# A change to a kernel

A Trainium2 kernel in raw Bass. Each change is traced through the code before it is run; then its result is given, and at the end why.

## The inputs

From the reference program:

~~~python
kernel_name = 'mk_conv_attn_hybrid_d2_conv_nhwc128_r2_4745e6'
~~~

The reference program's inputs, by name, type and shape:

~~~text
x: float32 [8, 32, 32, 64]
L0_conv_kernel: float32 [3, 3, 64, 64]
L0_conv_bias: float32 [64]
L0_conv_offset_w: float32 [3, 3, 64, 18]
L0_conv_offset_b: float32 [18]
L1_attn_Wq: float32 [64, 64]
L1_attn_bq: float32 [64]
L1_attn_Wk: float32 [64, 64]
L1_attn_bk: float32 [64]
L1_attn_Wv: float32 [64, 64]
L1_attn_bv: float32 [64]
L1_ffn_gate_w: float32 [32, 64]
L1_ffn_gate_b: float32 [32]
L1_ffn_weight1: float32 [32, 65, 256]
L1_ffn_weight2: float32 [32, 257, 64]
~~~

## The kernel

This version passes the check below. Parts that the changes do not touch are left out, as marked.

~~~python
from contextlib import ExitStack
import numpy as np
import concourse.bass as bass
from concourse import mybir
F32 = mybir.dt.float32
BF16 = mybir.dt.bfloat16
I32 = mybir.dt.int32
ALU = mybir.AluOpType
ACT = mybir.ActivationFunctionType
AX = mybir.AxisListType
B, H, W, C = 8, 32, 32, 64
T = H * W
P = 128
NT = T // P
BR = P // W
K = 3
NCH = NT + 1
HALO = 3
PR = 38
OCH = 2 * K * K
HB = 512
E, HID, TOP = 32, 256, 8
GI = P // E
NG = B // GI
LIMIT = 2.0
# ... lines 26 to 31 stand in the diff
PIECES = T // PW
REACH = 5
WQ, WK, WV = 0, P, 2 * P
VW = C + 1
WCOLS = WV + 2 * VW
def constants():
    p = np.arange(P)
    r, w = p // W, p % W
    ident = np.eye(P)
# ... lines 41 to 44 left out
    half = np.full((P, NT), -0.5)
# ... lines 46 to 55 left out
    at, cols = {"early": sum(parts[n].shape[1] for n in ("ident", "same", "diff", "half"))}, 0
    for n, a in parts.items():
        at[n] = (cols, cols + a.shape[1])
# ... lines 59 to 64 left out
def build(nc, dram, out):
    table, at = constants()
    x_blk = dram["x"].rearrange("b (t r) w c -> b (r w) t c", r=BR)
    near = nc.dram_tensor("near", (B, PIECES, K * K, KINDS * PW), F32, kind="Internal").ap()
    images = nc.dram_tensor("images", (B, C, T), F32, kind="Internal").ap()
    shifts = nc.dram_tensor("shifts", (B, P, 2 * P), F32, kind="Internal").ap()
    with ExitStack() as ctx:
        def sb(name, shape, dt=F32):
            return ctx.enter_context(nc.sbuf_tensor(name, shape, dt))
        def sem(name):
            return ctx.enter_context(nc.semaphore(name))
        const = sb("const", [P, table.shape[1]])
        def cst(name):
            return const[:, at[name][0]:at[name][1]]
        tok = sb("tok", [P, B, NT, C])
        wrow = sb("wrow", [P, 2, WCOLS])
        gate = sb("gate", [P, E + 1])
        s_past = sem("s_past")
        psum = ctx.enter_context(nc.psum_tensor("psum", [P, 8, HB], F32))
        ln2 = sb("ln2", [P, B, NT, C])
        logit_rows = sb("logits", [P, NG, T])
        logits = [logit_rows[:, g, :] for g in range(NG)]
        pm = sb("pm", [P, NG, T])
        with ExitStack() as conv:
            def csb(name, shape, dt=F32):
                return conv.enter_context(nc.sbuf_tensor(name, shape, dt))
            def csem(name):
                return conv.enter_context(nc.semaphore(name))
            img = csb("img", [P, 2, PR, W])
            flag = csb("flag", [1, 1], I32)
            kern = csb("kern", [P, K, K * C])
# ... lines 96 to 112 stand in the diff
        self.near, self.images, self.shifts, self.x_blk, self.s_past = near, images, shifts, x_blk, s_past
# ... lines 114 to 117 left out
        self.tents = sb("tents", [P, 2, KINDS * PW])
# ... lines 119 to 121 left out
        self.mx = sb("mx", [P, B + 1])
# ... lines 123 to 151 left out
    def tents_kept(self, eng, b):
        eng.wait_ge(self.s_near, 16 * 8 * (b + 1))
# ... lines 154 to 163 left out
        src = self.psum[C * h:C * h + C, self.bank(b), :].rearrange("c (q n) -> c q n", n=P)
# ... lines 165 to 200 left out
        pool.tensor_tensor(gs[:, 4:5], gs[:, 3:4], self.cst("half")[0:C, 0:1], ALU.pow).then_inc(self.s["rstd"], 1)
# ... lines 202 to 204 left out
        img, ow_pair, ow_last = self.img, self.ow_pair, self.ow_last
# ... lines 206 to 253 left out
    def largest_in_row(self, pe):
        pe.wait_ge(self.s["m1"], 1)
        pe.transpose(self.psum[0:1, 0, 0:P], self.mx[:, B:B + 1], self.cst("ident")).then_inc(self.s["m2"], 1)
    def largest_shift(self, dve):
        dve.wait_ge(self.s["m2"], 1)
        dve.tensor_reduce(self.mrow[:, 0:1], self.psum[0:1, 0, 0:P].rearrange("p (j c) -> p j c", c=32)[:, :, 0:K * K],
                          AX.XY, ALU.max).then_inc(self.s["m3"], 1)
# ... lines 261 to 267 stand in the diff
    KX = K * W
    NG4 = B * PIECES
    STG, RING, ZRING = 3, 4, 3
    RROWS = RING * BR
    DIAG = (RROWS + 1) * W
    WN = K * REACH * RROWS * W
    with ExitStack() as ctx:
        def sb(name, shape, dt=F32):
            return ctx.enter_context(nc.sbuf_tensor(name, shape, dt))
        def sem(name):
            return ctx.enter_context(nc.semaphore(name))
        stage = sb("stage", [P, STG, K, KINDS, PW])
        wring = sb("wring", [P, WN + DIAG])
        zring = sb("zring", [P, ZRING, BR, K * C])
        conv_sb = sb("conv_sb", [P, 2 * HB])
        exact = sb("exact", [P, 3, P], BF16)
        norm_tmp = sb("norm_tmp", [P, 2, NT, C])
        norm = Norm(sb, sem, cst, "an", norm_tmp, s_past)
        norm2 = Norm(sb, sem, cst, "rn", norm_tmp, s_past)
        u = sb("u", [P, 2, NT, C])
        keys = sb("keys", [P, HB])
# ... lines 289 to 293 left out
        prob = sb("prob", [P, 2, T])
        pT = sb("pT", [P, DEEP, T])
        oT = sb("oT", [P, HB])
# ... lines 297 to 308 left out
        late = (kern[:, :, :].rearrange("p a b -> p (a b)"), kbias[:, :], wrow[:, :, :].rearrange("p a b -> p (a b)"),
                gate[:, :])
        s_ones, s_exact, s_less, s_amm, s_asb = (sem(f"c_{n}") for n in ("ones", "exact", "less", "amm", "asb"))
# ... lines 312 to 318 stand in the diff
        slow_x = flat_stage[:, 0:XN]
        xpart = slow_x.rearrange("p (t x k q) -> p t x k q", t=NT, x=K, k=K)
        wt = zring.rearrange("p s r f -> p (s r f)")[:, 0:K * P].rearrange("p (x q) -> p x q", x=K)
# ... lines 322 to 326 left out
        pieces = [(slice(0, 2), slice(c, c + 1)) for c in range(NCH)]
        pieces += [(slice(2, 3), slice(c, min(c + 2, NCH))) for c in range(0, NCH, 2)]
        NP = len(pieces)
        def alone(a):
            return isinstance(a, int) and a == B - 1
# ... lines 332 to 457 left out
        def stands(at, name, n):
            return at.get(name, -1) == n
# ... lines 460 to 480 left out
        def load_flag(eng):
            return eng.value_load(flag[0:1, 0:1], min_val=0, max_val=1)
        def alive(b):
            return not isinstance(b, int) or 0 <= b < B
# ... lines 485 to 487 left out
        def image(a):
            return a % B
# ... lines 490 to 499 left out
        def pool_norm(pool, a, before):
            pool.wait_ge(s["ln2"], before)
            norm.gpsimd(pool, tok[:, image(a)], u[:, a % 2, :, 1:], a, s["ln"], s["pv"],
                        ONE + max(a - 1, 0) * (NT // 2), 1)
        def pool_norm2(pool, a, before):
# ... lines 505 to 514 stand in the diff
            dx = stage[0:KX, q % STG, :, 0, :]
            if step == 0:
                act.wait_ge(s_stage[q % STG], K * 16 * (q // STG + 1))
                act.activation(dx, dx, ACT.Abs, bias=cst("negx")[0:KX, 0:1]).then_inc(f["abs"], 1)
# ... lines 519 to 570 left out
        def act_turn(act, b):
            at, late, past = turn_tables(ACT_TURN, ACT_LAST, ACT_LATE, b)
            for n in range(at["n"]):
# ... lines 574 to 595 left out
                if b == B and stands(at, "choice", n):
                    choice.exponentials(act)
        def dve_attention(dve, a, n, at):
            if stands(at, "sum", n):
# ... lines 600 to 612 stand in the diff
                dve.tensor_copy(asked[:, 1, :], psum[:, 1, :]).then_inc(s["k_sb"], 1)
            t = which(at, "max", n)
            if t is not None:
                dve.wait_ge(s["sc"], ONE + a * NT + t + 1)
                dve.tensor_reduce(negmax[:, t:t + 1], wide(t, a), AX.XY, ALU.max, negate=True).then_inc(s["mx"], 1)
            if stands(at, "share", n):
                weighted = psum[:, 6:8, 0:NT // 2 * VW].rearrange("p k (i f) -> p k i f", f=VW)
                share = rsum[:, :].rearrange("p (k i) -> p k i", k=2)
# ... lines 621 to 623 left out
                dve.tensor_tensor(att[:, :, :].rearrange("p (k i) f -> p k i f", k=2), weighted[:, :, :, 0:C],
                                  share.unsqueeze(3).to_broadcast([P, 2, NT // 2, C]), ALU.mult).then_inc(s["at"], 1)
            if stands(at, "x2", n):
                dve.wait_ge(s["at"], ONE + a + 1)
                dve.tensor_tensor(tok[:, image(a)], tok[:, image(a)], att[:, :, :], ALU.add).then_inc(s["x2"], 1)
# ... lines 629 to 641 stand in the diff
            rows = wring[0:KX, 0:WN].rearrange("p (k d r) -> p k d r", k=K, d=REACH)
            place = slice(q % RING * PW, (q % RING + 1) * PW)
# ... lines 644 to 650 left out
        def dve_turn(dve, b):
# ... lines 652 to 838 left out
        def pe_turn(pe, b):
            touched = set()
            at, late, past = turn_tables(PE_TURN, PE_LAST, PE_LATE, b)
            for n in range(at["n"]):
# ... lines 843 to 861 left out
                if stands(at, "back", n) and alive(b - 1):
                    conv_back(pe, b - 1)
                if alive(b - 2):
# ... lines 865 to 876 stand in the diff
            sync.wait_ge(s_again, 16 * (B + 1))
            for b in range(B):
                sync.wait_ge(s["g_x1"], ONE + b)
                sync.dma_start(prep.rows(0), images[b].rearrange("c (h w) -> c h w", w=W)).then_inc(s["g_img"], 16)
# ... lines 881 to 886 stand in the diff
                pool.wait_ge(s["g_offs"], ONE + b + 1)
# ... lines 888 to 896 left out
        def act_again(act):
# ... lines 898 to 929 left out
        def dve_again(dve):
# ... lines 931 to 964 left out
                    dve_attention(dve, a, n, DVE_TURN)
# ... lines 966 to 971 stand in the diff
                pe.wait_ge(s["g_img"], ONE + b * 48 + 48)
# ... lines 973 to 1002 left out
                for q in range(4):
                    ins = pe.transpose(psum[:, 3, q * P:(q + 1) * P], conv_sb[:, q * P:(q + 1) * P], ident)
                ins.then_inc(s["g_xo"], 1)
            pe.wait_ge(s["g_x1"], ONE + B)
# ... lines 1007 to 1015 stand in the diff
                again(eng)
        with nc.Block() as block:
            @block.sync
            def _(sync):
                for b in range(2):
                    prep.load(sync, b)
                for name, dst in zip(late_names, late):
                    sync.dma_start(dst, dram[name]).then_inc(s_late, 16)
                for b in range(2, B):
                    prep.load(sync, b)
                for x in starts[0::3]:
                    sync.sem_inc(x, ONE)
                prep.second_half(sync, 0)
                prep.second_half(sync, 1)
                for q in range(NG4 + 4 * PIECES):
                    b, p = divmod(q, PIECES)
                    if p == 0 and b < B:
                        prep.keep_tents(sync, b)
                    if q < NG4:
                        load_piece(sync, q)
                    if p == 4 and 1 <= b and b + 1 < B:
                        prep.second_half(sync, b + 1)
# ... lines 1038 to 1044 stand in the diff
                pool.wait_ge(prep.s["pad0"], 1)
                pool.memset(u[:, :, :, 0:1], 1.0).then_inc(s_ones, 1)
                for x in starts[1::3]:
                    pool.sem_inc(x, ONE)
                pool.wait_ge(s_ones, 1)
# ... lines 1050 to 1058 stand in the diff
                act.dma_start(const[:, early:], dram["const"][:, early:]).then_inc(s_rest, 16)
                for name, dst in zip(soon_names, soon):
                    act.dma_start(dst, dram[name]).then_inc(s_rest, 16)
                act.wait_ge(prep.s["pad0"], 1)
                for b in range(2):
                    prep.keep_raw(act, b, 0)
                act.wait_ge(s_rest, 16 * (1 + len(soon)))
                act.wait_ge(s_late, 16 * len(late))
                prep.leave(act, 0)
                for step in range(2):
                    prep.tent(act, 0, step)
                for q in range(2):
                    keep_rows(act, q)
                for q in range(3):
                    column_tents(act, q, 0)
# ... lines 1074 to 1082 stand in the diff
                    dve.sem_inc(x, ONE)
                dve.wait_ge(prep.s["pad0"], 1)
                for b in range(2):
                    prep.keep_raw(dve, b, 1)
                    prep.statistics(dve, b)
                    prep.scales(dve, b)
                dve.wait_ge(s_rest, 16 * (1 + len(soon)))
                dve.tensor_copy(exact[:, 0, :], ident).then_inc(s_exact, 1)
                dve.tensor_copy(exact[:, 1, :], mask).then_inc(s_exact, 1)
                dve.memset(exact[:, 2, :], NEG).then_inc(s_exact, 1)
                dve.wait_ge(s_late, 16 * len(late))
                dve.tensor_tensor(wrow[:, 0, :], wrow[:, 0, :], wrow[:, 1, :], ALU.subtract).then_inc(s_less, 1)
                prep.distances(dve, 0)
# ... lines 1096 to 1104 stand in the diff
                prep.to_channels(pe, 0)
                prep.group_sums(pe, 0)
                prep.to_channels(pe, 1)
                pe.wait_ge(s_rest, 16 * (1 + len(soon)))
                pe.wait_ge(s_late, 16 * len(late))
                prep.group_sums(pe, 1)
                pe.wait_ge(prep.s["gcp"], 1)
                prep.offsets(pe, 0)
                pe.wait_ge(s_exact, 3)
                pe.wait_ge(s_ones, 1)
                pe.wait_ge(prep.s["off_sb"], 1)
                for q in range(2):
                    if q > 0:
                        pe.wait_ge(f["z_sb"], q)
                    mix_rows(pe, q)
                pe.wait_ge(s_less, 1)
# ... lines 1121 to 1129 stand in the diff
        self.small = sb(tag + "_small", [P, 3, NT])
        self.half = cst("half")
        self.s_past = s_past
        (self.s_sum, self.s_mean, self.s_xc, self.s_sq, self.s_var, self.s_eps,
         self.s_rstd) = (sem(f"{tag}_{n}") for n in ("sum", "mean", "xc", "sq", "var", "eps", "rstd"))
    def sums(self, dve, src, b):
        small = self.small
        dve.tensor_reduce(small[:, 0, :], src, AX.X, ALU.add).then_inc(self.s_sum, 1)
        dve.wait_ge(self.s_sum, b + 1)
        dve.tensor_scalar(small[:, 0, :], small[:, 0, :], -1.0 / C, None, ALU.mult).then_inc(self.s_mean, 1)
    def squares(self, dve, b):
# ... lines 1141 to 1146 stand in the diff
            return x.unsqueeze(2).to_broadcast([P, NT, n])
        pool.wait_ge(self.s_mean, b + 1)
        pool.wait_ge(done, ONE + b)
        pool.sem_inc(self.s_past, 1)
        pool.tensor_tensor(xc, src, spread(small[:, 0, :]), ALU.add).then_inc(self.s_xc, 1)
# ... lines 1152 to 1156 left out
        pool.wait_ge(self.s_eps, b + 1)
        pool.tensor_tensor(small[:, 2, :], small[:, 2, :], self.half, ALU.pow).then_inc(self.s_rstd, 1)
        pool.wait_ge(self.s_rstd, b + 1)
        pool.wait_ge(free, uses)
        pool.tensor_tensor(dst, xc[:, :, skip:], spread(small[:, 2, :], C - skip), ALU.mult).then_inc(done, 1)
# ... lines 1162 to 1364 stand in the diff
    kp = np.zeros((P, K, K * C), np.float32)
    for k, half in ((0, 0), (1, C), (2, 0)):
# ... lines 1367 to 1373 left out
    kbias = np.tile(f["L0_conv_bias"], 2).reshape(P, 1)
    lower = np.concatenate([f["L0_conv_bias"], np.zeros(C, np.float32)]).reshape(P, 1)
    wrow = np.zeros((P, 2, WCOLS), np.float32)
    for at, w, bias in ((WQ, f["L1_attn_Wq"], f["L1_attn_bq"]), (WK, f["L1_attn_Wk"], f["L1_attn_bk"])):
# ... lines 1378 to 1383 left out
    for h in range(2):
        cols = slice(WV + VW * h, WV + VW * h + C)
        wrow[C * h, 0, cols] = f["L1_attn_bv"]
        wrow[C * h, 0, WV + VW * h + C] = 1.0
        wrow[C * h + 1:C * h + C, 0, cols] = f["L1_attn_Wv"][1:]
# ... lines 1389 to 1400 stand in the diff
        "ow_pair": ow[0:2].reshape(P, K, 32),
# ... lines 1402 to 1407 left out
        "gate": np.concatenate([np.tile(f["L1_ffn_gate_w"].T, (2, 1)),
                                np.tile(f["L1_ffn_gate_b"], P // E)[:, None]], 1),
# ... lines 1410 to 1416 stand in the diff
    from concourse.bass_utils import run_bass_kernel_spmd
    nc = bacc.Bacc("TRN2", target_bir_lowering=False, num_devices=1)
    arrays = {f"in_{k}": np.ascontiguousarray(v) for k, v in lay_out(inputs).items()}
    dram = {k[3:]: nc.dram_tensor(k, a.shape, F32, kind="ExternalInput").ap() for k, a in arrays.items()}
# ... lines 1421 to 1423 left out
~~~

## The check

Each version is built for the chip and then run in the instruction-level simulator with its race detector on. The run must end, and the outputs must be finite and agree with the reference within bounds. A version can fail by a data race, a semaphore race, a deadlock, NaN or inf, wrong values, a read of memory that it has not written, or a refusal by the build. The simulator fills memory that was never written with NaN and refuses most reads of bytes that still belong to an earlier tile.

## Change 1, to the kernel above

~~~diff
--- before.py
+++ after.py
@@ -26,6 +26,7 @@
 WIN = 2 * BR
 GN_EPS, LN_EPS = 1e-5, 1e-5
 NEG = -2.0 ** 43
+LOWEST = -2.0 ** 127
 ONE = 1
 KINDS = 6
 PW = BR * W
@@ -96,17 +97,7 @@
             kbias = csb("kbias", [P, 2])
             prep = Offsets(csb, csem, cst, psum, tok, img, flag, near, images, shifts, x_blk, s_past)
             convolve_and_attend(nc, dram, cst, const, at, psum, tok, x_blk, prep, near, images, shifts, img, flag, kern,
-                                kbias, wrow, gate, ln2, logits, pm, s_past)
-        w1 = sb("w1", [C + 1, E, HID])
-        w2 = sb("w2", [P, 2, E, C])
-        b2 = sb("b2", [P, E * E // P, C])
-        pick = sb("pick", [P, NG, P + E - P // E])
-        s_w = sem("s_w")
-        lhs = sb("lhs", [C + 1, E, E])
-        route(nc, dram, cst, psum, ln2, logits, pm, lhs, w1, w2, b2, pick, s_w, s_past)
-        expert_out = sb("expert_out", [P, NG, GI, C])
-        mlp(nc, cst, psum, w1, w2, b2, pick, s_w, lhs, expert_out)
-        combine(nc, psum, tok, pm, expert_out, out)
+                                kbias, wrow, gate, ln2, logits, pm, s_past, out)
 class Offsets:
     def __init__(self, sb, sem, cst, psum, tok, img, flag, near, images, shifts, x_blk, s_past):
         self.cst, self.psum, self.tok, self.img, self.flag = cst, psum, tok, img, flag
@@ -261,7 +252,7 @@
         dve.wait_ge(self.s["m3"], 1)
         dve.tensor_scalar(self.flag[:, :], self.mrow[:, 0:1], LIMIT, None, ALU.is_ge).then_inc(self.s["m4"], 1)
 def convolve_and_attend(nc, dram, cst, const, at, psum, tok, x_blk, prep, near, images, shifts, img, flag, kern, kbias, wrow,
-                        gate, ln2, logits, pm, s_past):
+                        gate, ln2, logits, pm, s_past, out):
     ident, mask, fold = cst("ident"), cst("mask"), cst("fold")
     DEEP = 4
     XN = NT * K * K * W
@@ -312,7 +303,11 @@
         f = {n: sem("f_" + n) for n in "img abs tx w_ok z_mm z_sb mm conv_ok xo".split()}
         s_stage = [sem(f"f_stage{n}") for n in range(STG)]
         flat_stage = stage.rearrange("p s k n q -> p (s k n q)")
-        choice = Choice(sb, sem, "r0", logits[0], pm[:, 0, :], [flat_stage[:, n * T:(n + 1) * T] for n in range(3)])
+        flat_zring = zring.rearrange("p s r f -> p (s r f)")
+        flat_img = img.rearrange("p n r w -> p (n r w)")
+        choice = Choice(sb, sem, "r0", logits[0], pm[:, 0, :], [flat_zring[:, n * T:(n + 1) * T] for n in range(2)])
+        choice1 = Choice(sb, sem, "r1", logits[1], pm[:, 1, :], [flat_img[:, n * T:(n + 1) * T] for n in range(2)])
+        norm_late = conv_sb.rearrange("p (n t c) -> p n t c", n=2, t=NT)
         kp = flat_stage[:, XN:XN + K * K * C].rearrange("p (k f) -> p k f", k=K)
         off = prob[:, 0, 0:NT * OCH].rearrange("p (t o) -> p t o", t=NT)
         mix = wring[:, 0:K * NCH * K * C].rearrange("p (k c f) -> p k c f", k=K, c=NCH)
@@ -505,10 +500,12 @@
             pool.wait_ge(s["ln"], before)
             norm2.gpsimd(pool, tok[:, image(a)], ln2[:, image(a)], a, s["ln2"], s["xt2"], ONE + a)
         def pool_turn(pool, b):
-            if alive(b - 1):
+            if alive(b - 1) and b < B:
                 pool_norm(pool, b - 1, ONE + max(b - 2, 0))
-            if alive(b - 2):
-                pool_norm2(pool, b - 2, ONE + min(b, B))
+            if b == B:
+                norm.root(pool, B - 1)
+            if alive(b - 2) and b <= B:
+                pool_norm2(pool, b - 2, ONE + min(b, B - 1))
             if alive(b) and alive(b + 2):
                 prep.normalise(pool, b + 2)
         def column_tents(act, q, step):
@@ -600,13 +597,18 @@
                 dve.wait_ge(s["x1"], ONE + a + 1)
                 dve.sem_inc(s_past, 1)
                 norm.sums(dve, tok[:, image(a)], a)
-            if stands(at, "squares", n):
+                if alone(a):
+                    norm.vector(dve, norm_late, tok[:, image(a)], u[:, a % 2, :, 1:], a, s["ln"], s["pv"],
+                                ONE + (a - 1) * (NT // 2), 1)
+            if stands(at, "squares", n) and not alone(a):
                 norm.squares(dve, a)
             if stands(at, "sum2", n):
                 dve.wait_ge(s["x2"], ONE + a + 1)
                 dve.sem_inc(s_past, 1)
                 norm2.sums(dve, tok[:, image(a)], a)
-            if stands(at, "squares2", n):
+                if alone(a):
+                    norm2.vector(dve, norm_late, tok[:, image(a)], ln2[:, image(a)], a, s["ln2"], s["xt2"], ONE + a)
+            if stands(at, "squares2", n) and not alone(a):
                 norm2.squares(dve, a)
             if stands(at, "query", n):
                 dve.wait_ge(s["qk"], ONE + a + 1)
@@ -629,13 +631,14 @@
         def dve_choice(dve, step, run=0):
             if step == 0:
                 dve.wait_ge(s["lg_sb"], ONE + run * B + GI)
-                choice.largest(dve)
+                dve.wait_ge(f["mm"], 2 * PIECES * B)
+                choice.largest(dve, run)
             if step == 1:
-                choice.probabilities(dve, run)
+                choice.mark(dve, run)
             if step == 2:
-                choice.top_values(dve, run)
+                choice.taken(dve, run)
             if step == 3:
-                choice.mark(dve, run)
+                choice.share(dve, run)
             if step == 4:
                 choice.keep(dve, run)
         def weights(dve, q, ky):
@@ -865,12 +868,16 @@
                     pe_attention(pe, b - 2, n + past, late)
                 if alive(b - 1):
                     pe_attention(pe, b - 1, n, at)
+        def load_experts(sync):
+            for name, dst in (("w1", w1), ("w2", w2), ("b2", b2), ("pick", pick)):
+                sync.dma_start(dst, dram[name]).then_inc(s_w, 16)
         def fast_path_over(eng):
             eng.wait_ge(s["lg_sb"], ONE + B)
             eng.wait_ge(s["ln2"], ONE + B)
             eng.wait_ge(choice.s_tk, 1)
         def sync_again(sync):
             fast_path_over(sync)
+            sync.wait_ge(s_w, 16 * 4)
             for b in range(B):
                 sync.dma_start(tok[:, b, :, :], x_blk[b]).then_inc(s_again, 16)
             sync.dma_start(kp, dram["kp"]).then_inc(s_again, 16)
@@ -881,6 +888,9 @@
                 sync.dma_start(img[C:P, 0, HALO - 1:HALO - 1 + H, :],
                                images[b].rearrange("c (h w) -> c h w", w=W)).then_inc(s["g_img"], 16)
                 sync.dma_start(prep.offT[:, :, :], shifts[b].rearrange("p (h q) -> p h q", h=2)).then_inc(s["g_img"], 16)
+            sync.wait_ge(s["lg_sb"], ONE + 2 * B)
+            sync.wait_ge(choice.s_tk, 2)
+            load_experts(sync)
         def pool_again(pool):
             fast_path_over(pool)
             with pool.Fori(0, B) as b:
@@ -966,6 +976,8 @@
             for step in range(5):
                 dve_choice(dve, step, 1)
             dve.wait_ge(choice.s_tk, 2)
+            dve.wait_ge(s["lg_sb"], ONE + 2 * B)
+            dve.wait_ge(s_w, 2 * 16 * 4)
         def pe_again(pe):
             fast_path_over(pe)
             with pe.Fori(0, B) as b:
@@ -1007,9 +1019,167 @@
             for a in range(B, 2 * B):
                 for n in range(2 * PE_TURN["n"]):
                     pe_attention(pe, a, n, PE_TURN)
-        def unless_near(eng, again):
+            pe.wait_ge(s_w, 2 * 16 * 4)
+            pe.wait_ge(choice.s_tk, 2)
+        STRIPS = P // E
+        NI = E // STRIPS
+        w1 = wring[0:C + 1, 0:E * HID].rearrange("p (e f) -> p e f", e=E)
+        w2 = flat_stage[:, 0:2 * E * C].rearrange("p (f e c) -> p f e c", f=2, e=E)
+        b2 = flat_stage[:, 2 * E * C:2 * E * C + 2 * C]
+        pick = flat_stage[:, 2 * E * C + 2 * C:2 * E * C + 2 * C + NG * 2 * P].rearrange("p (g i q) -> p g i q", g=NG, i=2)
+        flat_pT = pT.rearrange("p d t -> p (d t)")
+        takenT = flat_pT[:, 0:NG * T].rearrange("p (g t q) -> p g t q", g=NG, t=NT)
+        h_sb = flat_pT[:, NG * T:NG * T + NI * HID].rearrange("p (i f) -> p i f", i=NI)
+        hT = prob.rearrange("p n t -> p (n t)").rearrange("p (i f q) -> p i f q", i=NI, f=2)
+        lhs = prep.tents.rearrange("p h n -> p (h n)")[0:C + 1, 0:E * E + 2 * E]
+        pooled = oT[:, 0:NG * C]
+        outs = keys[:, 0:2 * C].rearrange("p (i c) -> p i c", i=2)
+        rows_out = keys[:, 2 * C:4 * C].rearrange("p (g c) -> p g c", g=NG)
+        BLOCK = 4 * E + 2 * STRIPS
+        s_w = sem("s_w")
+        r = {n: sem("r_" + n) for n in "tt tT tV po pS pt pA pV h gelu t hT o out moved rows y xA xD stA stS pad".split()}
+        layer1 = psum[:, 0:4, :].rearrange("p a q -> p (a q)").rearrange("p (i q) -> p i q", i=NI)
+        ON_ACT, ON_DVE = (2, 3, 6, 7), (0, 1, 4, 5)
+        out_tok = out.rearrange("b (t r) w c -> (r w) b t c", r=BR)
+        def expert_columns(i2, part, width):
+            return lhs[part, i2 * 4 * STRIPS * E:i2 * 4 * STRIPS * E + 4 * BLOCK].rearrange(
+                "c (i s) -> c i s", s=BLOCK)[:, :, 0:STRIPS * E].rearrange("c i (j k) -> c i j k", k=E)[:, :, :, width]
+        def pooled_columns(eng_op, g, i2):
+            return (expert_columns(i2, slice(0, C), slice(GI * g, GI * g + GI)),
+                    psum[0:C, 6 + g, 0:P].rearrange("c (u i j) -> c i j u", u=GI, i=NI)[:, 4 * i2:4 * i2 + 4, :, :])
+        def pool_tail(pool):
+            prep.tents_kept(pool, B - 1)
+            pool.memset(lhs, 0.0).then_inc(r["pad"], 1)
+            pool.wait_ge(r["pad"], 1)
+            for i2 in range(2):
+                pool.memset(expert_columns(i2, slice(C, C + 1), slice(0, B)), 1.0).then_inc(r["pad"], 1)
+                pool.wait_ge(r["pad"], 2 + i2)
+        def dve_tail(dve):
+            dve.wait_ge(s["lg_sb"], ONE + B)
+            choice1.largest(dve)
+            choice1.mark(dve)
+            choice1.taken(dve)
+            choice1.share(dve)
+            choice1.keep(dve)
+            dve.wait_ge(r["tt"], 4)
+            dve.tensor_copy(takenT[:, 1, 4:NT, :].rearrange("p t q -> p (t q)"), psum[:, 3, :]).then_inc(r["tV"], 1)
+            dve.wait_ge(r["pad"], 3)
+            for g in range(NG):
+                dve.wait_ge(r["pt"], g + 1)
+                dst, src = pooled_columns(dve, g, 1)
+                dve.tensor_copy(dst, src).then_inc(r["pV"], 1)
+            for n in range(NI // 2):
+                dve.wait_ge(r["t"], n + 1)
+                dve.tensor_copy(hT[:, 2 * n:2 * n + 2].rearrange("p i f q -> p (i f q)"), psum[:, 4 + n, :]
+                                ).then_inc(r["hT"], 1)
+            dve.wait_ge(r["o"], 1)
+            dve.wait_ge(s_w, 16 * 4)
+            dve.tensor_tensor(outs.rearrange("p i c -> p (i c)"), psum[:, 0, 0:2 * C], b2, ALU.add).then_inc(r["out"], 1)
+            dve.wait_ge(r["moved"], 1)
+            dve.tensor_copy(rows_out.rearrange("p g c -> p (g c)"), psum[:, 1, 0:NG * C]).then_inc(r["rows"], 1)
+            for b in ON_DVE:
+                dve.wait_ge(r["y"], b // GI + 1)
+                x = tok[:, b].rearrange("p t c -> p (t c)")
+                dve.tensor_tensor(x, psum[:, b, :], x, ALU.add).then_inc(r["xD"], 1)
+        def act_tail(act):
+            choice1.exponentials(act)
+            act.wait_ge(r["pad"], 3)
+            for g in range(NG):
+                for half in range(2 - g):
+                    act.wait_ge(r["tt"], 2 * g + half + 1)
+                    act.activation(takenT[:, g, 4 * half:4 * half + 4, :].rearrange("p t q -> p (t q)"),
+                                   psum[:, 2 * g + half, :], ACT.Copy).then_inc(r["tT"], 1)
+                act.wait_ge(r["po"], g + 1)
+                act.activation(pooled[:, g * C:(g + 1) * C], psum[:, 4 + g, 0:C], ACT.Copy).then_inc(r["pS"], 1)
+                act.wait_ge(r["pt"], g + 1)
+                dst, src = pooled_columns(act, g, 0)
+                act.activation(dst, src, ACT.Copy).then_inc(r["pA"], 1)
+            for n in range(NI // 2):
+                act.wait_ge(r["h"], n + 1)
+                act.activation(h_sb[:, 2 * n:2 * n + 2, :], layer1[:, 2 * n:2 * n + 2, :], ACT.Gelu).then_inc(r["gelu"], 1)
+            for k, b in enumerate(ON_ACT):
+                act.wait_ge(r["y"], b // GI + 1)
+                act.activation(tok[:, b].rearrange("p t c -> p (t c)"), psum[:, b, :], ACT.Copy).then_inc(r["xA"], 1)
+                if k % 2 == 1:
+                    for m in (k - 1, k):
+                        act.wait_ge(r["xA"], m + 1)
+                        act.dma_start(out_tok[:, ON_ACT[m]], tok[:, ON_ACT[m]]).then_inc(r["stA"], 16)
+            act.wait_ge(r["stA"], 16 * len(ON_ACT))
+        def sync_tail(sync):
+            for k, b in enumerate(ON_DVE):
+                sync.wait_ge(r["xD"], k + 1)
+                sync.dma_start(out_tok[:, b], tok[:, b]).then_inc(r["stS"], 16)
+            sync.wait_ge(r["stS"], 16 * len(ON_DVE))
+        def hidden_turned(pe, n):
+            pe.wait_ge(r["gelu"], n + 1)
+            for i in (2 * n, 2 * n + 1):
+                for f in range(2):
+                    m = 2 * i + f
+                    ins = pe.transpose(psum[:, 4 + m // 4, m % 4 * P:(m % 4 + 1) * P], h_sb[:, i, f * P:(f + 1) * P], ident)
+            ins.then_inc(r["t"], 1)
+        def tokens_ahead(pe, b):
+            pe.matmul(psum[:, b, :], ident, tok[:, b].rearrange("p t c -> p (t c)"), start=True, stop=False,
+                      skip_group_check=True)
+        def pe_tail(pe):
+            pe.wait_ge(s["lg_sb"], ONE + B)
+            for g in range(NG):
+                pe.wait_ge((choice, choice1)[g].s_tk, 1)
+                for t in range(NT):
+                    ins = pe.transpose(psum[:, 2 * g + t // 4, t % 4 * P:(t % 4 + 1) * P], pm[:, g, t * P:(t + 1) * P], ident)
+                    if t % 4 == 3:
+                        ins.then_inc(r["tt"], 1)
+                pe.wait_ge(r["tT"], 2 + g)
+                if g == 1:
+                    pe.wait_ge(r["tV"], 1)
+                for t in range(NT):
+                    for k in range(GI):
+                        ins = pe.matmul(psum[E * k:E * k + E, 4 + g, 0:C], takenT[:, g, t, E * k:E * k + E],
+                                        ln2[:, g * GI + k, t, :], start=(t == 0), stop=(t == NT - 1))
+                ins.then_inc(r["po"], 1)
+                pe.wait_ge(r["pS"], g + 1)
+                pe.transpose(psum[0:C, 6 + g, 0:P], pooled[:, g * C:(g + 1) * C], ident).then_inc(r["pt"], 1)
+            pe.wait_ge(s_w, 16 * 4)
+            pe.wait_ge(r["pA"], NG)
+            pe.wait_ge(r["pV"], NG)
+            for i in range(NI):
+                for j in range(STRIPS):
+                    e = STRIPS * i + j
+                    ins = pe.matmul(layer1[E * j:E * j + E, i, :], lhs[:, E * e:E * e + E], w1[:, e, :], start=True, stop=True)
+                if i % 2 == 1:
+                    ins.then_inc(r["h"], 1)
+                if i % 2 == 1 and i > 2:
+                    hidden_turned(pe, i // 2 - 1)
+            hidden_turned(pe, NI // 2 - 1)
+            tokens_ahead(pe, 2)
+            tokens_ahead(pe, 3)
+            for i in range(NI):
+                if i % 2 == 0:
+                    pe.wait_ge(r["hT"], i // 2 + 1)
+                for f in range(2):
+                    for j in range(STRIPS):
+                        ins = pe.matmul(psum[E * j:E * j + E, 0, i // 4 * C:(i // 4 + 1) * C], hT[:, i, f, E * j:E * j + E],
+                                        w2[:, f, STRIPS * i + j, :], start=(i % 4 == 0 and f == 0), stop=(i % 4 == 3 and f == 1))
+            ins.then_inc(r["o"], 1)
+            tokens_ahead(pe, 6)
+            tokens_ahead(pe, 7)
+            pe.wait_ge(r["out"], 1)
+            for g in range(NG):
+                for i2 in range(2):
+                    ins = pe.matmul(psum[:, 1, g * C:(g + 1) * C], pick[:, g, i2, :], outs[:, i2, :],
+                                    start=(i2 == 0), stop=(i2 == 1))
+            ins.then_inc(r["moved"], 1)
+            pe.wait_ge(r["rows"], 1)
+            for g in range(NG):
+                for t in range(NT):
+                    for k in range(GI):
+                        b = g * GI + k
+                        ins = pe.matmul(psum[:, b, t * C:(t + 1) * C], pm[E * k:E * k + E, g, t * P:(t + 1) * P],
+                                        rows_out[E * k:E * k + E, g, :], start=(b in ON_DVE), stop=True, skip_group_check=True)
+                ins.then_inc(r["y"], 1)
+        def flag_set(eng):
             eng.wait_ge(prep.s["m4"], 1)
-            large = load_flag(eng)
+            return load_flag(eng)
+        def unless_near(eng, large, again):
             with eng.If(large < 1):
                 eng.nop()
             with eng.Else():
@@ -1038,7 +1208,11 @@
                 for n in range(2):
                     sync.wait_ge(prep.s_img[n], 16 * (B // 2))
                     sync.wait_ge(prep.s_shift[n], 16 * (B // 2))
-                unless_near(sync, sync_again)
+                sync.wait_ge(f["mm"], 2 * PIECES * B)
+                sync.wait_ge(f["w_ok"], K * NG4)
+                load_experts(sync)
+                unless_near(sync, flag_set(sync), sync_again)
+                sync_tail(sync)
             @block.gpsimd
             def _(pool):
                 pool.memset(img[:, :, :, :], 0.0).then_inc(prep.s["pad0"], 1)
@@ -1050,9 +1224,11 @@
                 pool.wait_ge(s_const, 16)
                 for b in range(2):
                     prep.normalise(pool, b)
-                for b in range(B + 2):
+                for b in range(B + 1):
                     pool_turn(pool, b)
-                unless_near(pool, pool_again)
+                pool_tail(pool)
+                norm2.root(pool, B - 1)
+                unless_near(pool, flag_set(pool), pool_again)
             @block.scalar
             def _(act):
                 act.dma_start(const[:, 0:early], dram["const"][:, 0:early]).then_inc(s_const, 16)
@@ -1074,9 +1250,12 @@
                     column_tents(act, q, 1)
                 act.wait_ge(s_amm, 1)
                 act.activation(wA[:, :], psum[:, 4, 0:P], ACT.Copy, scale=scale).then_inc(s_asb, 1)
-                for b in range(B + 1):
+                for b in range(B):
                     act_turn(act, b)
-                unless_near(act, act_again)
+                large = flag_set(act)
+                act_turn(act, B)
+                unless_near(act, large, act_again)
+                act_tail(act)
             @block.vector
             def _(dve):
                 for x in starts[2::3]:
@@ -1096,9 +1275,12 @@
                 for q in range(2):
                     for ky in range(K):
                         weights(dve, q, ky)
-                for b in range(B + 1):
+                for b in range(B):
                     dve_turn(dve, b)
-                unless_near(dve, dve_again)
+                large = flag_set(dve)
+                dve_turn(dve, B)
+                unless_near(dve, large, dve_again)
+                dve_tail(dve)
             @block.tensor
             def _(pe):
                 pe.wait_ge(s_const, 16)
@@ -1121,9 +1303,12 @@
                 pe.matmul(psum[:, 4, 0:P], wrow[0:C, 0, WQ:WQ + P], wrow[0:C, 0, WK:WK + P],
                           start=True, stop=True).then_inc(s_amm, 1)
                 pe.wait_ge(s_asb, 1)
-                for b in range(B + 1):
+                for b in range(B):
                     pe_turn(pe, b)
-                unless_near(pe, pe_again)
+                large = flag_set(pe)
+                pe_turn(pe, B)
+                unless_near(pe, large, pe_again)
+                pe_tail(pe)
 class Norm:
     def __init__(self, sb, sem, cst, tag, tmp, s_past):
         self.tmp = tmp
@@ -1141,6 +1326,24 @@
         small = self.small
         dve.wait_ge(self.s_sq, b + 1)
         dve.tensor_reduce(small[:, 1, :], self.tmp[:, 1], AX.X, ALU.add).then_inc(self.s_var, 1)
+    def vector(self, dve, tmp, src, dst, b, done, free, uses, skip=0):
+        xc, sq, small = tmp[:, 0], tmp[:, 1], self.small
+        def spread(x, n=C):
+            return x.unsqueeze(2).to_broadcast([P, NT, n])
+        dve.wait_ge(self.s_mean, b + 1)
+        dve.tensor_tensor(xc, src, spread(small[:, 0, :]), ALU.add).then_inc(self.s_xc, 1)
+        dve.wait_ge(self.s_xc, b + 1)
+        dve.tensor_tensor(sq, xc, xc, ALU.mult).then_inc(self.s_sq, 1)
+        dve.wait_ge(self.s_sq, b + 1)
+        dve.tensor_reduce(small[:, 1, :], sq, AX.X, ALU.add).then_inc(self.s_var, 1)
+        dve.wait_ge(self.s_var, b + 1)
+        dve.tensor_scalar(small[:, 2, :], small[:, 1, :], 1.0 / C, LN_EPS, ALU.mult, ALU.add).then_inc(self.s_eps, 1)
+        dve.wait_ge(self.s_rstd, b + 1)
+        dve.wait_ge(free, uses)
+        dve.tensor_tensor(dst, xc[:, :, skip:], spread(small[:, 2, :], C - skip), ALU.mult).then_inc(done, 1)
+    def root(self, pool, b):
+        pool.wait_ge(self.s_eps, b + 1)
+        pool.tensor_tensor(self.small[:, 2, :], self.small[:, 2, :], self.half, ALU.pow).then_inc(self.s_rstd, 1)
     def gpsimd(self, pool, src, dst, b, done, free, uses, skip=0):
         xc, sq, small = self.tmp[:, 0], self.tmp[:, 1], self.small
         def spread(x, n=C):
@@ -1162,203 +1365,32 @@
 class Choice:
     def __init__(self, sb, sem, tag, logits, pm, work):
         self.logits, self.pm = logits, pm
-        self.ex, self.pr, self.left = work
+        self.ex, self.left = work
         self.nmx, self.tsum, self.top = (sb(tag + "_nmx", [P, 1]), sb(tag + "_tsum", [P, 2]),
                                          sb(tag + "_top", [P, TOP]))
-        (self.s_mx, self.s_ex, self.s_rc, self.s_pr, self.s_top, self.s_rep,
-         self.s_tk) = (sem(f"{tag}_{n}") for n in ("mx", "ex", "rc", "pr", "top", "rep", "tk"))
-    def largest(self, dve):
-        dve.tensor_reduce(self.nmx[:, :], self.logits, AX.X, ALU.max, negate=True).then_inc(self.s_mx, 1)
+        (self.s_top, self.s_mx, self.s_ex, self.s_rep, self.s_flag, self.s_rc,
+         self.s_tk) = (sem(f"{tag}_{n}") for n in ("top", "mx", "ex", "rep", "flag", "rc", "tk"))
+    def largest(self, dve, run=0):
+        dve.max(self.top[:, :], self.logits).then_inc(self.s_top, 1)
+        dve.wait_ge(self.s_top, run + 1)
+        dve.tensor_scalar(self.nmx[:, :], self.top[:, 0:1], -1.0, None, ALU.mult).then_inc(self.s_mx, 1)
     def exponentials(self, act, run=0):
         act.wait_ge(self.s_mx, run + 1)
         act.activation(self.ex, self.logits, ACT.Exp, bias=self.nmx[:, 0:1],
                        accum_out=self.tsum[:, 0:1]).then_inc(self.s_ex, 1)
-    def probabilities(self, dve, run=0):
+    def mark(self, dve, run=0):
+        dve.match_replace(self.left, self.top[:, :], self.logits, LOWEST).then_inc(self.s_rep, 1)
+    def taken(self, dve, run=0):
+        dve.wait_ge(self.s_rep, run + 1)
+        dve.tensor_scalar(self.left, self.left, LOWEST / 2, None, ALU.is_lt).then_inc(self.s_flag, 1)
+    def share(self, dve, run=0):
         dve.wait_ge(self.s_ex, run + 1)
         dve.reciprocal(self.tsum[:, 1:2], self.tsum[:, 0:1]).then_inc(self.s_rc, 1)
+    def keep(self, dve, run=0):
         dve.wait_ge(self.s_rc, run + 1)
-        dve.tensor_scalar(self.pr, self.ex, self.tsum[:, 1:2], None, ALU.mult).then_inc(self.s_pr, 1)
-    def top_values(self, dve, run=0):
-        dve.wait_ge(self.s_pr, run + 1)
-        dve.max(self.top[:, :], self.pr).then_inc(self.s_top, 1)
-    def mark(self, dve, run=0):
-        dve.wait_ge(self.s_top, run + 1)
-        dve.match_replace(self.left, self.top[:, :], self.pr, -1.0).then_inc(self.s_rep, 1)
-    def keep(self, dve, run=0):
-        dve.wait_ge(self.s_rep, run + 1)
-        dve.scalar_tensor_tensor(self.pm, self.left, 0.0, self.pr, ALU.is_lt, ALU.mult).then_inc(self.s_tk, 1)
-def route(nc, dram, cst, psum, ln2, logits, pm, lhs, w1, w2, b2, pick, s_w, s_past):
-    ident = cst("ident")
-    with ExitStack() as ctx:
-        def sb(name, shape, dt=F32):
-            return ctx.enter_context(nc.sbuf_tensor(name, shape, dt))
-        def sem(name):
-            return ctx.enter_context(nc.semaphore(name))
-        work = sb("work", [P, 3, T])
-        choice = Choice(sb, sem, "r1", logits[1], pm[:, 1, :], [work[:, n, :] for n in range(3)])
-        takenT = sb("takenT", [P, NG, NT, P])
-        s = {n: sem("r_" + n) for n in "pad tt tT po pT".split()}
-        with nc.Block() as block:
-            @block.sync
-            def _(sync):
-                sync.dma_start(w1[:, :, :], dram["w1"]).then_inc(s_w, 16)
-                sync.dma_start(w2[:, :, :, :], dram["w2"]).then_inc(s_w, 16)
-                sync.dma_start(b2[:, :, :], dram["b2"]).then_inc(s_w, 16)
-                sync.dma_start(pick[:, :, :], dram["pick"]).then_inc(s_w, 16)
-            @block.gpsimd
-            def _(pool):
-                pool.memset(lhs[0:C, :, :], 0.0).then_inc(s["pad"], 1)
-                pool.wait_ge(s["pad"], 1)
-                pool.memset(lhs[C:C + 1, :, :], 1.0).then_inc(s["pad"], 1)
-                pool.wait_ge(s["pad"], 2)
-            @block.vector
-            def _(dve):
-                choice.largest(dve)
-                choice.probabilities(dve)
-                choice.top_values(dve)
-                choice.mark(dve)
-                choice.keep(dve)
-                dve.wait_ge(choice.s_tk, 1)
-            @block.scalar
-            def _(act):
-                choice.exponentials(act)
-                act.wait_ge(s["pad"], 2)
-                for g in range(NG):
-                    act.wait_ge(s["tt"], g + 1)
-                    act.activation(takenT[:, g].rearrange("p a q -> p (a q)"),
-                                   psum[:, 2 * g:2 * g + 2, :].rearrange("p a q -> p (a q)"),
-                                   ACT.Copy).then_inc(s["tT"], 1)
-                    act.wait_ge(s["po"], g + 1)
-                    for h in range(2):
-                        act.activation(lhs[0:C, :, g * GI + h:(g + 1) * GI:2].rearrange("c e q -> c q e"),
-                                       psum[C * h:C * h + C, 4 + g, 0:GI // 2 * E]
-                                       .rearrange("c (q e) -> c q e", e=E), ACT.Copy).then_inc(s["pT"], 1)
-                act.wait_ge(s["pT"], 2 * NG)
-            @block.tensor
-            def _(pe):
-                for g in range(NG):
-                    if g == 1:
-                        pe.wait_ge(choice.s_tk, 1)
-                    for t in range(NT):
-                        ins = pe.transpose(psum[:, 2 * g + t // 4, (t % 4) * P:(t % 4 + 1) * P],
-                                           pm[:, g, t * P:(t + 1) * P], ident)
-                    ins.then_inc(s["tt"], 1)
-                    pe.wait_ge(s["tT"], g + 1)
-                    for q in range(GI // 2):
-                        for t in range(NT):
-                            for h in range(2):
-                                u = 2 * q + h
-                                ins = pe.matmul(psum[C * h:C * h + C, 4 + g, E * q:E * q + E],
-                                                ln2[:, g * GI + u, t, :], takenT[:, g, t, E * u:E * u + E],
-                                                start=(t == 0), stop=(t == NT - 1))
-                    ins.then_inc(s["po"], 1)
-def mlp(nc, cst, psum, w1, w2, b2, pick, s_w, lhs, expert_out):
-    ident = cst("ident")
-    QN = P // E
-    NI = E // QN
-    with ExitStack() as ctx:
-        def sb(name, shape, dt=F32):
-            return ctx.enter_context(nc.sbuf_tensor(name, shape, dt))
-        def sem(name):
-            return ctx.enter_context(nc.semaphore(name))
-        h = sb("h", [P, NI, HID])
-        hT = sb("hT", [P, NI, 2, P])
-        outs = sb("outs", [P, NI, C])
-        s = {n: sem("e_" + n) for n in "h gelu t hT o out moved zero kept".split()}
-        layer1 = psum[:, 0:4, :].rearrange("p a q -> p (a q)").rearrange("p (i q) -> p i q", i=NI)
-        with nc.Block() as block:
-            @block.tensor
-            def _(pe):
-                pe.wait_ge(s_w, 16 * 4)
-                for i in range(NI):
-                    for j in range(QN):
-                        e = QN * i + j
-                        ins = pe.matmul(layer1[E * j:E * j + E, i, :], lhs[:, e, :], w1[:, e, :],
-                                        start=True, stop=True)
-                    ins.then_inc(s["h"], 1)
-                for i in range(NI):
-                    pe.wait_ge(s["gelu"], i // 2 + 1)
-                    for f in range(2):
-                        n = 2 * i + f
-                        ins = pe.transpose(psum[:, 4 + n // 4, (n % 4) * P:(n % 4 + 1) * P],
-                                           h[:, i, f * P:(f + 1) * P], ident)
-                    ins.then_inc(s["t"], 1)
-                for i in range(NI):
-                    if i % 2 == 0:
-                        pe.wait_ge(s["hT"], i // 2 + 1)
-                    for f in range(2):
-                        for j in range(QN):
-                            ins = pe.matmul(psum[E * j:E * j + E, 0, i * C:(i + 1) * C],
-                                            hT[:, i, f, E * j:E * j + E], w2[:, f, QN * i + j, :],
-                                            start=(f == 0), stop=(f == 1))
-                ins.then_inc(s["o"], 1)
-                pe.wait_ge(s["out"], 1)
-                for g in range(NG):
-                    for i in range(NI):
-                        first = (NI - 1 - i) * QN
-                        ins = pe.matmul(psum[:, 1, g * C:(g + 1) * C], pick[:, g, first:first + P], outs[:, i, :],
-                                        start=(i == 0), stop=(i == NI - 1))
-                ins.then_inc(s["moved"], 1)
-            @block.scalar
-            def _(act):
-                for n in range(NI // 2):
-                    act.wait_ge(s["h"], 2 * n + 2)
-                    act.activation(h[:, 2 * n:2 * n + 2, :], layer1[:, 2 * n:2 * n + 2, :],
-                                   ACT.Gelu).then_inc(s["gelu"], 1)
-            @block.vector
-            def _(dve):
-                for n in range(NI // 2):
-                    dve.wait_ge(s["t"], 2 * n + 2)
-                    dve.tensor_copy(hT[:, 2 * n:2 * n + 2].rearrange("p i f q -> p (i f q)"),
-                                    psum[:, 4 + n, :]).then_inc(s["hT"], 1)
-                dve.wait_ge(s["o"], 1)
-                dve.tensor_tensor(outs.rearrange("p i f -> p (i f)"), psum[:, 0, :],
-                                  b2.rearrange("p i f -> p (i f)"), ALU.add).then_inc(s["out"], 1)
-                dve.wait_ge(s["moved"], 1)
-                dve.wait_ge(s["zero"], 1)
-                for u in range(GI):
-                    rows = slice(E * u, E * u + E)
-                    dve.tensor_copy(expert_out[rows, :, u, :],
-                                    psum[rows, 1, 0:NG * C].rearrange("p (g f) -> p g f", g=NG)).then_inc(s["kept"], 1)
-                dve.wait_ge(s["kept"], GI)
-            @block.gpsimd
-            def _(pool):
-                pool.memset(expert_out[:, :, :, :], 0.0).then_inc(s["zero"], 1)
-def combine(nc, psum, tok, pm, expert_out, out):
-    pieces = [(g, h) for g in range(NG) for h in range(NT // 2)]
-    out_tok = out.rearrange("b (t r) w c -> (r w) b t c", r=BR)
-    with ExitStack() as ctx:
-        def sem(name):
-            return ctx.enter_context(nc.semaphore(name))
-        s = {n: sem("f_" + n) for n in "y x st_sync st_act".split()}
-        def store(eng, odd, done):
-            for n, (g, h) in enumerate(pieces):
-                images, t = slice(g * GI, (g + 1) * GI), 2 * h + odd
-                eng.wait_ge(s["x"], n + 1)
-                eng.dma_start(out_tok[:, images, t, :], tok[:, images, t, :]).then_inc(done, 16)
-            eng.wait_ge(done, 16 * len(pieces))
-        with nc.Block() as block:
-            @block.tensor
-            def _(pe):
-                for n, (g, h) in enumerate(pieces):
-                    for t in (2 * h, 2 * h + 1):
-                        ins = pe.matmul(psum[:, n, t % 2 * GI * C:(t % 2 + 1) * GI * C],
-                                        pm[:, g, t * P:(t + 1) * P], expert_out[:, g].rearrange("p u f -> p (u f)"),
-                                        start=True, stop=True)
-                    ins.then_inc(s["y"], 1)
-            @block.vector
-            def _(dve):
-                for n, (g, h) in enumerate(pieces):
-                    x = tok[:, g * GI:(g + 1) * GI, 2 * h:2 * h + 2, :]
-                    dve.wait_ge(s["y"], n + 1)
-                    dve.tensor_tensor(x, psum[:, n, :].rearrange("p (t u f) -> p u t f", t=2, u=GI), x,
-                                      ALU.add).then_inc(s["x"], 1)
-            @block.sync
-            def _(sync):
-                store(sync, 0, s["st_sync"])
-            @block.scalar
-            def _(act):
-                store(act, 1, s["st_act"])
+        dve.wait_ge(self.s_flag, run + 1)
+        dve.scalar_tensor_tensor(self.pm, self.ex, self.tsum[:, 1:2], self.left, ALU.mult, ALU.mult
+                                 ).then_inc(self.s_tk, 1)
 def lay_out(inputs):
     f = {k: np.asarray(v) for k, v in inputs.items()}
     taps = f["L0_conv_kernel"].reshape(K * K, C, C)
@@ -1389,12 +1421,13 @@
         wrow[C * h + 1:C * h + C, 1, cols] = f["L1_attn_Wv"][0]
     w2 = f["L1_ffn_weight2"]
     strips = P // E
-    shift = E - strips
-    pick = np.zeros((P, NG, P + shift), np.float32)
-    for g in range(NG):
-        for u in range(GI):
-            for j in range(strips):
-                pick[E * j + g * GI + u, g, E * u + j + shift] = 1.0
+    pick = np.zeros((P, NG, 2, P), np.float32)
+    b2 = np.zeros((P, 2, C), np.float32)
+    for e in range(E):
+        i2, i4, j = e // (4 * strips), e // strips % 4, e % strips
+        for b in range(B):
+            pick[E * j + B * i4 + b, b // GI, i2, E * (b % GI) + e] = 1.0
+            b2[E * j + B * i4 + b, i2] = w2[e, HID]
     return {
         "x": f["x"],
         "const": constants()[0],
@@ -1410,7 +1443,7 @@
         "w1": np.ascontiguousarray(f["L1_ffn_weight1"].transpose(1, 0, 2)),
         "w2": np.ascontiguousarray(w2[:, :HID].reshape(E, 2, P, C).transpose(2, 1, 0, 3)),
         "pick": pick,
-        "b2": np.repeat(w2[:, HID].reshape(E * E // P, P // E, C).transpose(1, 0, 2), E, 0),
+        "b2": b2.reshape(P, 2 * C),
     }
 def kernel(**inputs):
     import concourse.bacc as bacc
~~~

### Trace

1. The hunks in order.
   - `LOWEST = -2.0 ** 127` is added. The `route`, `mlp` and `combine` blocks go, and `out` is passed down.
   - `choice` work moves from stage to `flat_zring`; `choice1` gets `flat_img`; `norm_late` views `conv_sb`.
   - `pool_turn` runs to B. Image 7 is normalised on DVE by `norm.vector` and `norm2.vector`, with Pool doing only `root`.
   - `dve_choice` waits on `f["mm"]` and has reordered steps.
   - `load_experts` and `s_w` move to sync; the again path adds waits on 64 and 128.
   - The tails are new: views of wring, stage, pT, prob, tents, oT and keys, all eight banks, and the semaphores `r`.
   - The flag is loaded before turn B. `Choice` now picks on logits. Host `pick` and `b2` take new layouts.

2. Sizes of the views.
   - w1 takes 32*256 = 8192 columns; wring has 7680 + 17*32 = 8224.
   - w2, b2 and pick end at 4096 + 128 + 512 = 4736; stage has 3*3*6*128 = 6912.
   - takenT and h_sb take 2048 + 2048, all of pT's 4096. hT takes 8*2*128 = 2048, all of prob.
   - lhs takes 1088 of tents' 1536 columns. `choice` takes 2048 of zring's 2304, and `choice1` 2048 of img's 2432.
   - keys and oT have room. All fit.

3. `expert_columns`: the address is 512*i2 + 136*i + 32*j + k. Expert e = 16*i2 + 4*i + j starts at 32*e = 512*i2 + 128*i + 32*j, so its live columns are 8*i + b, at most 31. The slice for i2=1 ends at 512 + 544 = 1056, below 1088. Other columns stay zero with a zero bias row, so their Gelu is 0 and adding four experts into one strip mixes nothing. Host `pick` and `b2` use row E*j + B*i4 + b, the same layout.

4. Does DVE/Pool sharing of norm counters hang at image 7?
   - Pool turn 7 does norm(6) and norm2(5). Turn 8 does `norm.root(7)`, then norm2(6) after `s["ln"]` reaches 8, which Pool itself supplied.
   - `norm.vector` waits s_xc 8, s_sq 8 and s_rstd 8: seven increments per image 0..6 plus one for image 7.
   - The earlier pool order was already norm(7) before norm2(6), so DVE's squares(7) had to precede squares2(6). The work now sits at "sum" for 7, and the root needs only Pool's turn 7 finished. No cycle appears.

5. Can DVE overwrite `small` while Pool still reads it for image 6?
   - For `norm`, DVE's "query" of 6 waits `qk`, which follows ln(6).
   - For `norm2`, `vector` writes small[:,1] and small[:,2], and its `xt2` wait comes only before the last product. Pool's last product for image 6 is ordered only if DVE has already waited on something behind it. The printed DVE route is share(7), through PE's work for 7; PE's queue meets xt2(6), which needs ln2(6), earlier than the same step for 7. The tables fixing the position are left out, so no fault is shown.
   - `s["ln2"]`'s last increment follows `xt2` >= 8, so it cannot stand in for image 6's.

6. Choice. `dve.max` gives s_top, which is waited on before nmx; ACT waits s_mx; `taken` waits s_rep; `share` waits s_ex; `keep` waits s_rc and s_flag. -2^127 is finite in fp32 and below -2^126. Picking by logits gives the same order as by probabilities. ACT's write of `ex` into zring follows s_mx, hence the 128 of `f["mm"]`. The increments of `f["mm"]` are left out.

7. Expert loads. Sync waits `f["mm"]` 128 and `f["w_ok"]` 192 before overwriting wring and stage. In the again path it waits s_w 64, loads `kp` over w2, and reloads the experts after lg_sb ONE+16 and s_tk 2. DVE and PE there wait 128, so the tails' wait on 64 cannot pass on old bytes.

8. Tail counts. `tt` runs 1,2 (g=0) and 3,4 (g=1). ACT waits 1,2,3; DVE waits 4. PE waits tT 2 then 3, plus tV. Pooled matmuls write one quadrant per k in bank 4+g, so their starts do not disturb each other. `pt` goes to bank 6+g. `h` increments at odd i, one per bank 0..3; gelu n reads bank n; transposes fill bank 4+n; hT waits 1..4.

9. Final banks. tokens_ahead(2), (3) follow gelu 4, and (6), (7) follow hT 4. For banks 2,3,6,7 the y product has start=False on bits set by the identity matmul, so it adds. For banks 0,1,4,5 each column range is written once with start=True, which clears bits and keeps data. Row tile k writes only banks k and 4+k, so the Trainium skill's warning about different row tiles in one bank does not bite. Bank 0 is free after `out` and bank 1 after `rows`.

10. ACT and DVE on bank 6+g. `pooled_columns(act, g, 0)` and `pooled_columns(dve, g, 1)` both follow `pt` >= g+1 and read psum[0:C, 6+g] with no wait between them. The destinations are disjoint lhs columns, and both are reads. The Trainium skill's PSUM page says two engines reading one bank and quadrant collide on the chip. As a memory race no byte is written by either, and PE's overwrite waits pA 2 and pV 2. Whether the check counts two reads as a conflict is not shown; this is the riskiest access.

11. Does loading the flag before turn B hang? ACT, PE and DVE wait m4 before turn 8, so `largest_shift` has to be issued by turn 7. Its place is left out. The normalisation runs two images ahead (`prep.normalise(pool, b + 2)`), so all shifts are likely known before turn 7, which fits.

12. Removed block boundaries. PE's tail opens with lg_sb ONE+B and s_tk; DVE's with lg_sb; ACT's exponentials with s_mx; the lhs clear with `tents_kept`; PE's lhs read with pA and pV, each behind pad 3. tok is stored after xD and xA. All bytes read in the tails are written first.

13. Weighing. Counts, layouts and capacities agree, and write-read pairs close. The riskiest open item is the double read of bank 6+g; its later overwrite is closed by `pe.wait_ge(r["pV"], NG)` and the pA wait. Behind it stand the unseen place of m4 and the norm2 `small` order. A pass is the likelier forecast, with a bank conflict as the main alternative.

Verdict before the run: it passes the check (chance of passing: 62 in 100).

### Result

The version failed with a data race.

~~~text
PsumBankConflict: PSUM bank conflict (core 0): DVE READ(psum) and the earlier Activation READ(psum) both use PSUM bank 6, partitions 0-31, and nothing orders them: the earlier instruction is Activation instruction #452 and engine DVE is only synchronized with Activation instructions through #451.
Prior Instruction I-2981 : ACT Activation wait:S[r_pt]>=1 out=[dt.float32@tents_set:[[1536, 64], [136, 4], [32, 4], [1, 4]]] in=[dt.float32@psum_set+3072:[[4096, 64], [1, 16], [32, 4]], 0, 1, 0] func=ActivationFunctionType.Copy  update:S[r_pA]++1
Current Instruction I-4400 : DVE TensorCopy wait:S[r_pt]>=1 out=[dt.float32@tents_set+512:[[1536, 64], [136, 4], [32, 4], [1, 4]]] in=[dt.float32@psum_set+3088:[[4096, 64], [1, 16], [32, 4]]]  update:S[r_pV]++1
  F
~~~

## Trying a fix

Step 10 found it: DVE I-4400 (psum_set+3088) and ACT I-2981 (psum_set+3072, #452) both wait only for `r_pt` >= 1 and read bank 6, partitions 0-31. DVE must also wait for ACT's `r_pA` at g+1, which mends bank 7 too.

~~~diff
--- before.py
+++ after.py
@@ -1067,4 +1067,5 @@
             for g in range(NG):
                 dve.wait_ge(r["pt"], g + 1)
+                dve.wait_ge(r["pA"], g + 1)
                 dst, src = pooled_columns(dve, g, 1)
                 dve.tensor_copy(dst, src).then_inc(r["pV"], 1)
~~~

ACT raises `pA` once per g, on the very read that collides, so DVE's read of bank 6+g now follows it. ACT waits for nothing that DVE raises after this point until the hidden layer, and PE's pass for g=1 needs only `tV`, raised before the loop, so no cycle forms. The other tail reads use separate banks at any one time. The remaining risk is a later fault that the stop at I-4400 hid, perhaps in the expert layers or the again path. Chance of passing: 80 in 100.

The patched version passed the check.

The run confirms that the added wait on `r["pA"]` ends the conflict, though the patched version was not run on a chip. It cures the fault and gives up the overlap of the two reads. Letting one engine copy both halves would also do. The forecast's "needs only `tV`" is false: PE's pass for g=1 also waits on `choice1.s_tk`, `tT` and `pS`; none depends on the new wait.

## Why change 1 failed

Two engines in one PSUM bank and the same 32-partition quadrant need an order, reads included: that is the message's rule and the Trainium skill's PSUM page. Before the change, ACT alone copied both halves of the pooled result into `lhs`, so queue order kept the reads apart.

A chip would be exposed too. That page measures ScalarE reads overlapping VectorE reads in one bank and quadrant as `PSUM_COLLISION`, with wrong data.

The trace in hindsight. Step 10 found the exact pair and saw "no wait between them", yet it closed with "Whether the check counts two reads as a conflict is not shown". The check as printed names data races without naming bank conflicts, but the step had itself reported the page's rule that two engines' reads collide.

Two things were weighed wrongly. Disjoint `lhs` destinations do not matter when the shared bank is the hazard, and "no byte is written by either" applies a memory-race test to a bank rule. PE's later waits on `r["pA"]` and `r["pV"]` order PE's overwrite, so what Step 13 calls "closed" never touched the pair. The finding should have been ranked as the likelier outcome.

Step 4's "the root needs only Pool's turn 7 finished" is false: `root` also waits for DVE's increment of `s_eps`. Its "seven increments per image 0..6" should read one increment for each of images 0 to 6. Step 11's "which fits" inferred the place of `largest_shift`, which rests on lines left out; it was not established. Step 5's order on `small` stayed open; the patched version leaves those lines alone and passed. The view sizes of Step 2 and the tail counts of Step 8 hold.

To carry over. When a change lets two different engines access PSUM, for instance by splitting one tile's evacuation between ScalarE and VectorE, check that some chain of waits orders the two accesses whenever they share a bank and quadrant; disjoint columns and read-only access do not excuse it.
